# A change to a kernel

A Trainium2 kernel in Tile for eight cores. Each change is traced through the code before it is run; then its result is given, and at the end why.

## The inputs

From the reference program:

~~~python
kernel_name = 'mk_flamingo_gated_d1_seqx_r4_076500'
~~~

The reference program's inputs, by name, type and shape, before any split over the cores:

~~~text
x: bfloat16 [4, 512, 1024]
ctx_4096: bfloat16 [4, 64, 1024]
g_xattn: bfloat16 [1]
g_ffn: bfloat16 [1]
L0_xattn_Wq: bfloat16 [1024, 1024]
L0_xattn_bq: bfloat16 [1024]
L0_xattn_Wk: bfloat16 [1024, 1024]
L0_xattn_bk: bfloat16 [1024]
L0_ffn_weight: bfloat16 [1024, 1024]
L0_ffn_bias: bfloat16 [1024]
L0_ffn_gate_w: bfloat16 [8, 1024]
L0_ffn_in_channel_scale: bfloat16 [8, 1024]
L0_ffn_out_channel_scale: bfloat16 [8, 1024]
~~~

## The kernel

This version passes the check below.

~~~python
import math
from concourse import bass, mybir
from concourse.libnrt import (
    PhysicalAddress,
    get_dma_mask_from_physical,
    logical_to_physical_core_id,
)
from concourse.masks import make_identity
BF = mybir.dt.bfloat16
F32 = mybir.dt.float32
ACTF = mybir.ActivationFunctionType
ALU = mybir.AluOpType
AX = mybir.AxisListType
POOL, SP = mybir.EngineType.Pool, mybir.EngineType.SP
ENGINES = {POOL, SP, mybir.EngineType.PE, mybir.EngineType.DVE, mybir.EngineType.Activation}
D = 1024
NC8 = D // 128
EPS = 1e-5
def input_shard_spec():
    return {
        "x": ("core_a", ("core_b", "hbm"), None),
        "ctx_4096": ("core_a", None, None),
        "L0_xattn_Wq": (("core_b", "hbm"), None),
        "L0_xattn_Wk": (("core_b", "hbm"), None),
        "L0_xattn_bq": (("core_b", "hbm"),),
        "L0_xattn_bk": (("core_b", "hbm"),),
    }
def _rank(arm, r):
    base = arm.logical - arm.logical % 8
    return PhysicalAddress.from_phys(logical_to_physical_core_id(base + r, 0))
def kernel(tc, ins, outs):
    nc = tc.nc
    with tc.sbuf_pool(name="sb", bufs=1) as P, tc.psum_pool(name="ps", bufs=1) as PS:
        with tc.manual_schedule(engines=ENGINES):
            _body(tc, nc, P, PS, ins, outs[0])
def _body(tc, nc, P, PS, ins, out):
    x, ctx = ins["x"], ins["ctx_4096"]
    wq, wk = ins["L0_xattn_Wq"], ins["L0_xattn_Wk"]
    bq, bk = ins["L0_xattn_bq"], ins["L0_xattn_bk"]
    w = ins["L0_ffn_weight"]
    V, S, T, G = nc.vector, nc.scalar, nc.tensor, nc.gpsimd
    J = range(2)
    def sb(name, shape, dt=BF):
        return P.tile(shape, dt, name=name)
    def ps(tag, shape, dt, bufs):
        return PS.tile(shape, dt, name=tag, tag=tag, bufs=bufs)
    def big():
        return ps("b", [128, 512], F32, 5)
    def trp(tag="b", bufs=5):
        return ps(tag, [128, 1024], BF, bufs)
    def after(inst, dep, why):
        tc.add_manual_dep(inst.ins, dep.ins.name,
                          mybir.DependencyInfo(mybir.DependencyClass.Sync, mybir.DependencyReason.DATA), reason=why)
    ctxn = sb("ctxn", [128, D])
    nc.sync.dma_start(out=ctxn[:], in_=ctx[:, :, :].rearrange("b p d -> (b p) d"))
    wkn = sb("wkn", [128, 2, D])
    for dc in J:
        nc.sync.dma_start(out=wkn[:, dc, :], in_=wk[dc * 128:(dc + 1) * 128, :])
    xn = [sb(f"xn{j}", [128, D]) for j in J]
    wqs = sb("wqs", [128, 2, D])
    bkc = sb("bkc", [128, 2])
    bqc = sb("bqc", [128, 2])
    gg = sb("gg", [128, 2])
    gate = sb("gate", [8, D])
    mhalf = sb("mhalf", [128, 2], F32)
    V.memset(mhalf[:], -0.5)
    scr = sb("scr", [128, 2], F32)
    S.activation(scr[:], mhalf[:], ACTF.Exp)
    S.dma_start(out=gate[:], in_=ins["L0_ffn_gate_w"][:, :])
    S.dma_start(out=gg[:, 0:1], in_=ins["g_xattn"][:].unsqueeze(0).to_broadcast([128, 1]))
    S.dma_start(out=gg[:, 1:2], in_=ins["g_ffn"][:].unsqueeze(0).to_broadcast([128, 1]))
    with nc.allow_non_contiguous_dma(reason="256 bias elements"):
        S.dma_start(out=bkc[:], in_=bk[:].rearrange("(c p) -> p c", p=128))
        S.dma_start(out=bqc[:], in_=bq[:].rearrange("(c p) -> p c", p=128))
    ident = sb("ident", [128, 128])
    make_identity(nc, ident[:])
    warm = sb("warm", [128, 512])
    V.memset(warm[:], 0.0)
    onec = sb("onec", [128, 128])
    V.memset(onec[:], 1.0)
    io = sb("io", [128, 2, D])
    V.memset(io[:], 0.0)
    ctxb = sb("ctxb", [128, 2, D])
    V.memset(ctxb[:], 0.0)
    BROW = (64, 0)
    at = [sb(f"at{j}", [128, 128]) for j in J]
    e2 = [sb(f"e2{j}", [128, 128]) for j in J]
    r2m = [sb(f"r2m{j}", [128, 72]) for j in J]
    aT = [sb(f"aT{j}", [128, 128]) for j in J]
    for t in at + e2 + aT:
        V.memset(t[:], 0.0)
    def filler(n):
        wp = big()
        for _ in range(n):
            i = T.matmul(wp[:], warm[:, 0:128], warm[:], start=True, stop=True)
        return i
    wl = filler(5)
    d = nc.sync.dma_start(out=wqs[:], in_=wq[:, :].rearrange("(c p) d -> p c d", p=128))
    after(d, wl, "the entry barrier goes first")
    nc.sync.dma_start(out=xn[0][:], in_=x[0])
    wn = [sb(f"wn{i}", [128, D]) for i in J]
    wno = sb("wno", [128, D])
    wnh = sb("wnh", [128, 512])
    for arm in tc.SwitchCoreId([SP], n=128):
        g = arm.logical % 4
        nc.sync.dma_start(out=wno[:], in_=w[(4 + g) * 128:(5 + g) * 128, :])
        nc.sync.dma_start(out=wnh[:], in_=w[(2 + g % 2) * 128:(3 + g % 2) * 128, g // 2 * 512:g // 2 * 512 + 512])
    nc.sync.dma_start(out=xn[1][:], in_=x[1])
    nc.sync.dma_start(out=io[0:8, 0, :], in_=ins["L0_ffn_in_channel_scale"][:, :])
    nc.sync.dma_start(out=io[0:8, 1, :], in_=ins["L0_ffn_out_channel_scale"][:, :])
    part = [sb(f"part{j}", [128, 4, 144]) for j in J]
    rs = [sb(f"rs{j}", [128, 4, 144]) for j in J]
    msum = [sb(f"msum{j}", [128, 144]) for j in J]
    mf = [sb(f"mf{j}", [128, 4, 144]) for j in J]
    PIECES = [(j, lo, lo + 256) for j in J for lo in range(0, D, 256)]
    every = [sb(f"every{i}", [128, 8, hi - lo]) for i, (j, lo, hi) in enumerate(PIECES)]
    sA = sb("sA", [128, 2, NC8, 128])
    sH = sb("sH", [128, 4, 4, 128])
    sB = sb("sB", [128, 4, NC8, 128])
    shared = [t[:] for t in rs + mf + every] + [sB[:], sH[:]]
    with tc.collective(replica_groups=[list(range(8))], shared_outs=shared, sems=6 + 2 * len(PIECES)) as cc:
        def transposed(src, *tag):
            tp = trp(*tag)
            for c in range(NC8):
                T.transpose(tp[:, c * 128:(c + 1) * 128], src[:, c * 128:(c + 1) * 128], ident[:])
            return tp[:].rearrange("p (c k) -> p c k", k=128)
        def transposed2(dst, src):
            for h in J:
                evac(dst, halfway(src, h), h)
        def halfway(src, h):
            tp = trp()
            for k in range(4):
                c = h * 4 + k
                T.transpose(tp[:, k * 128:(k + 1) * 128], src[:, c * 128:(c + 1) * 128], ident[:])
            return tp[:, 0:512].rearrange("p (c k) -> p c k", k=128)
        def evac(dst, tpv, h):
            if h == 0:
                S.activation(dst[:, 0:4, :], tpv, ACTF.Copy)
            else:
                V.tensor_copy(dst[:, 4:8, :], tpv)
        PT = sb("PT", [128, NC8, 144])
        transposed2(PT[:, :, 8:136], ctxn)
        wkT = [sb(f"wkT{dc}", [128, NC8, 128]) for dc in J]
        for dc in J:
            transposed2(wkT[dc], wkn[:, dc, :])
        bkf = sb("bkf", [128, 2], F32)
        G.tensor_copy(bkf[:], bkc[:])
        bqb = sb("bqb", [128, 2, 128])
        G.tensor_copy(bqb[:], bqc[:].unsqueeze(2).to_broadcast([128, 2, 128]))
        tg = sb("tg", [128, 2], F32)
        S.activation(tg[:], gg[:], ACTF.Tanh)
        kT = sb("kT", [128, 2, 128])
        kfirst = None
        for dc in J:
            kps = big()
            for c in range(NC8):
                i = T.matmul(kps[:, 0:128], wkT[dc][:, c, :], PT[:, c, 8:136], start=c == 0, stop=c == NC8 - 1)
                kfirst = kfirst or i
            V.tensor_scalar(kT[:, dc, :], kps[:, 0:128], bkf[:, dc:dc + 1], None, ALU.add)
        cmp_ = big()
        for c in range(NC8):
            T.matmul(cmp_[:, 0:1], PT[:, c, 8:136], onec[:, 0:1], start=c == 0, stop=c == NC8 - 1)
        gtp = trp()
        for c in range(NC8):
            T.transpose(gtp[:, c * 8:(c + 1) * 8], gate[:, c * 128:(c + 1) * 128], ident[0:8, 0:8])
        gv = gtp[:, 0:64].rearrange("p (c e) -> p c e", e=8)
        V.tensor_copy(PT[:, :, 0:8], gv)
        V.tensor_copy(PT[:, :, 136:144], gv)
        ncm = sb("ncm", [128, 1], F32)
        V.tensor_scalar(ncm[:], cmp_[:, 0:1], -1.0 / D, None, ALU.mult)
        ctxc = sb("ctxc", [128, D])
        parts = []
        for j in J:
            for h in J:
                mps = big()
                for k in range(4):
                    c = h * 4 + k
                    for dc in range(2):
                        T.matmul(mps[:, k * 64:(k + 1) * 64], wqs[:, dc, c * 128:(c + 1) * 128],
                                 kT[:, dc, j * 64:(j + 1) * 64], start=dc == 0, stop=dc == 1)
                o = part[j][:, 2 * h:2 * h + 2, 0:128]
                mv_ = mps[:, 0:256].rearrange("p (q c) -> p q c", q=2)
                if h == 1 and j == 0:
                    V.tensor_copy(o, mv_)
                else:
                    S.activation(o, mv_, ACTF.Copy)
            cps = big()
            for dc in range(2):
                T.matmul(cps[:, 0:64], bqb[:, dc, :], kT[:, dc, j * 64:(j + 1) * 64], start=dc == 0, stop=dc == 1)
            parts.append(S.activation(part[j][:, :, 128:144], cps[:, 0:64].rearrange("p (q c) -> p q c", q=4),
                                      ACTF.Copy, scale=1.0 / 32.0))
        for i in J:
            d = nc.sync.dma_start(out=wn[i][:], in_=w[i * 128:(i + 1) * 128, :])
            after(d, parts[0], "weights travel behind the exchange")
        def loads(dep):
            for j in J:
                d = nc.sync.dma_start(out=ctxb[j * 64:j * 64 + 64, j, :], in_=ctx[j])
                after(d, dep, "these travel behind the exchange")
                nc.sync.dma_start(out=ctxb[BROW[j]:BROW[j] + 1, j, :], in_=ins["L0_ffn_bias"][:].unsqueeze(0))
        for arm in tc.SwitchCoreId([POOL], n=128):
            me = arm.logical % 8
            for j in J:
                cc.remote_dma_fused([bass.RemoteDMATransfer(
                    dma_engine_mask=0xF << (4 * q), srcs=[part[j][:, q, :]],
                    dsts=[bass.Dst(rs[j][:, me % 4, :], rid=_rank(arm, me - me % 4 + q).rid,
                                   pnc=_rank(arm, me - me % 4 + q).pnc, write_sem=cc.sems[j].sem)])
                    for q in range(4)])
        for j in J:
            cc.wait_inc(cc.sems[j], 16, acquire=[rs[j][:]])
        def rsum(j):
            rp = big()
            for k in range(4):
                T.matmul(rp[:, 0:144], ident[:], rs[j][:, k, :], start=k == 0, stop=k == 3)
            mcopy = S.activation(msum[j][:], rp[:, 0:144], ACTF.Copy)
            if j == 0:
                loads(mcopy)
        def gather4(*moves):
            for arm in tc.SwitchCoreId([POOL], n=128):
                me = arm.logical % 8
                for src, dst, sem in moves:
                    cc.remote_dma_fused([bass.RemoteDMATransfer(
                        dma_engine_mask=0xFFFF, srcs=[src[:]],
                        dsts=[bass.Dst(dst[:, me % 4], rid=_rank(arm, me ^ dx).rid, pnc=_rank(arm, me ^ dx).pnc,
                                       write_sem=sem.sem) for dx in range(4)])])
            for src, dst, sem in moves:
                cc.wait_inc(sem, 64, acquire=[dst[:]])
        xcT = [sb(f"xcT{j}", [128, NC8, 128]) for j in J]
        vv = sb("vv", [128, 2], F32)
        v1e = sb("v1e", [128, 2], F32)
        r1 = sb("r1", [128, 2], F32)
        st = [sb(f"st{j}", [128, 2, 6], F32) for j in J]
        mv = [sb(f"mv{j}", [128, 2], F32) for j in J]
        xc = [sb(f"xc{j}", [128, D]) for j in J]
        def bn(j, h):
            V.bn_stats(st[j][:, h, :], xn[j][:, h * 512:(h + 1) * 512])
        def aggr(j):
            V.bn_aggr(mv[j][:], st[j][:])
        def center(j):
            V.tensor_scalar(xc[j][:], xn[j][:], mv[j][:, 0:1], None, ALU.subtract)
        def vstat(j):
            V.tensor_scalar(vv[:, j:j + 1], mv[j][:, 1:2], EPS, 1024.0, ALU.add, ALU.mult)
            G.tensor_tensor(r1[:, j:j + 1], vv[:, j:j + 1], mhalf[:, 0:1], ALU.pow)
        def veps(j):
            V.tensor_scalar(v1e[:, j:j + 1], mv[j][:, 1:2], EPS, None, ALU.add)
        us = [None, None]
        def uxc(j):
            us[j] = ps("u", [128, 512], F32, 1)
            for c in range(NC8):
                T.matmul(us[j][:, 0:72], xcT[j][:, c, :], PT[:, c, j * 72:j * 72 + 72], start=c == 0, stop=False)
        CE = [(slice(8, 72), slice(0, 8)), (slice(0, 64), slice(64, 72))]
        rowb = sb("rowb", [128, 144], F32)
        def gates():
            for j in J:
                G.tensor_copy(at[j][:, BROW[j]:BROW[j] + 1], tg[:, 1:2])
        def rowsums():
            sums = big()
            for c in range(NC8):
                T.matmul(sums[:, 0:144], onec[:], PT[:, c, :], start=c == 0, stop=c == NC8 - 1)
            return sums
        def grams():
            gram = big()
            for c in range(NC8):
                T.matmul(gram[:, 0:144], PT[:, c, 8:136], PT[:, c, :], start=c == 0, stop=c == NC8 - 1)
            return gram
        def gram1(j):
            gw = slice(j * 72, j * 72 + 72)
            V.scalar_tensor_tensor(r2m[j][:], rowb[:, gw], ncm[:], gram[:, gw], ALU.mult, ALU.add)
        def gram2(j):
            V.tensor_scalar(r2m[j][:, CE[j][0]], r2m[j][:, CE[j][0]], 0.5, None, ALU.mult)
        tps = {}
        def signT(i):
            tps[i] = transposed(wn[i], "sg", 2)
        def sign(i):
            S.activation(sA[:, i], tps[i], ACTF.Sign)
        sown = sb("sown", [128, NC8, 128])
        shalf = sb("shalf", [128, 4, 128])
        def signown():
            S.activation(sown[:], transposed(wno, "sg", 2), ACTF.Sign)
        def halfT():
            tps["h"] = tp = trp("sg", 2)
            for c in range(4):
                T.transpose(tp[:, c * 128:(c + 1) * 128], wnh[:, c * 128:(c + 1) * 128], ident[:])
        def signhalf():
            S.activation(shalf[:], tps["h"][:, 0:512].rearrange("p (c k) -> p c k", k=128), ACTF.Sign)
        eps, s, nm, e1, es, v2, ls, eT, q, r2, cf, yT, zT, xb, os, aps, aTb = ([None, None] for _ in range(17))
        def scores(j):
            s[j] = big()
            for c in range(NC8):
                T.matmul(s[j][:, 0:64], xcT[j][:, c, :], mf[j][:, c // 2, (c % 2) * 64:(c % 2) * 64 + 64],
                         start=c == 0, stop=c == NC8 - 1)
        def soft1(j):
            sp_ = s[j]
            s[j] = sb(f"s{j}", [128, 64], F32)
            V.scalar_tensor_tensor(s[j][:].rearrange("p (q c) -> p q c", q=4),
                                   sp_[:, 0:64].rearrange("p (q c) -> p q c", q=4), r1[:, j:j + 1],
                                   mf[j][:, :, 128:144], ALU.mult, ALU.add)
        def soft2(j):
            smax(j)
            sexp(j)
        def smax(j):
            nm[j] = sb(f"nm{j}", [128, 1], F32)
            V.tensor_reduce(nm[j][:], s[j][:], AX.X, ALU.max, negate=True)
        def sexp(j):
            e1[j] = sb(f"e1{j}", [128, 64], F32)
            es[j] = sb(f"es{j}", [128, 1], F32)
            S.activation(e1[j][:], s[j][:], ACTF.Exp, bias=nm[j][:], accum_out=es[j][:])
        def soft3(j):
            V.reciprocal(es[j][:], es[j][:])
        def soft4(j):
            V.tensor_scalar(at[j][:, j * 64:j * 64 + 64], e1[j][:], es[j][:], tg[:, 0:1], ALU.mult, ALU.mult)
        def attend(j):
            tp = trp()
            T.transpose(tp[:, 0:128], at[j][:], ident[:])
            aps[j] = tp
        def attend2(j):
            o, i = aT[j][j * 64:j * 64 + 64, :], aps[j][j * 64:j * 64 + 64, 0:128]
            if j == 0:
                V.tensor_copy(o, i)
            else:
                S.activation(o, i, ACTF.Copy)
        def attend3(j):
            aTb[j] = sb(f"aTb{j}", [128, 128])
            S.activation(aTb[j][:], aps[j][:, 0:128], ACTF.Copy)
        def router1(j):
            router1a(j)
            router1b(j)
        def router1a(j):
            T.matmul(us[j][:, 0:72], aT[j][:], r2m[j][:], start=False, stop=True)
        def router1b(j):
            u = us[j]
            dj = sb(f"dj{j}", [128, 64], F32)
            v2[j] = sb(f"v2{j}", [128, 1], F32)
            V.scalar_tensor_tensor(dj[:], u[:, CE[j][0]], 2.0 / D, at[j][:, j * 64:j * 64 + 64], ALU.mult, ALU.mult,
                                   accum_out=v2[j][:])
            nl = sb(f"nl{j}", [128, 1], F32)
            V.tensor_reduce(nl[:], u[:, CE[j][1]], AX.X, ALU.max, negate=True)
            V.tensor_scalar(v2[j][:], v2[j][:], v1e[:, j:j + 1], EPS, ALU.add, ALU.max)
            r2[j] = sb(f"r2{j}", [128, 1], F32)
            G.tensor_tensor(r2[j][:], v2[j][:], mhalf[:, 0:1], ALU.pow)
            ls[j] = sb(f"ls{j}", [128, 8], F32)
            V.tensor_scalar(ls[j][:], u[:, CE[j][1]], nl[:], None, ALU.add)
        def router2(j):
            q[j] = sb(f"q{j}", [128, 1], F32)
            S.activation(e2[j][:, 0:8], ls[j][:], ACTF.Exp, scale=r2[j][:], accum_out=q[j][:])
        def route(j):
            tp = trp()
            T.transpose(tp[:, 0:128], e2[j][:], ident[:])
            eps[j] = tp
        def route2(j):
            tp = eps[j]
            eT[j] = sb(f"eT{j}", [128, 128])
            V.tensor_copy(eT[j][:], tp[:, 0:128])
        def coef(j):
            coef1(j)
            coef2(j)
            coef3(j)
        def coef1(j):
            V.reciprocal(q[j][:], q[j][:])
        def coef2(j):
            V.tensor_tensor(q[j][:], q[j][:], q[j][:], ALU.mult)
        def coef3(j):
            cf[j] = sb(f"cf{j}", [128, 1], F32)
            V.tensor_scalar(cf[j][:], q[j][:], r2[j][:], tg[:, 1:2], ALU.mult, ALU.mult)
        yps, ips = {}, {}
        def ypart(j, hf):
            yT[j] = yT[j] or sb(f"yT{j}", [128, NC8, 128])
            h4 = slice(hf * 4, (hf + 1) * 4)
            yp = big()
            yps[j, hf] = yp
            whole = j == 0
            if whole:
                T.matmul(yp[:], ident[:], xcT[j][:, h4, :].rearrange("p c t -> p (c t)"), start=True, stop=False)
            for k in range(4):
                c = hf * 4 + k
                T.matmul(yp[:, k * 128:(k + 1) * 128], ctxc[:, c * 128:(c + 1) * 128], aT[j][:],
                         start=not whole, stop=k == 3 or not whole)
        def yevac(j, hf):
            src = yps[j, hf][:].rearrange("p (c t) -> p c t", t=128)
            dst = yT[j][:, hf * 4:(hf + 1) * 4, :]
            S.activation(dst, src, ACTF.Copy)
        def yadd(j, hf):
            dst = yT[j][:, hf * 4:(hf + 1) * 4, :]
            V.tensor_tensor(dst, dst, xcT[j][:, hf * 4:(hf + 1) * 4, :], ALU.add)
        xps, ops = {}, {}
        def resid(j, hf):
            resid1(j, hf)
            resid2(j, hf)
        def resid1(j, hf):
            xb[j] = xb[j] or sb(f"xb{j}", [128, D])
            cl = slice(hf * 512, (hf + 1) * 512)
            xps[j, hf] = xp = big()
            if j == 0:
                T.matmul(xp[:], ident[:], xn[j][:, cl], start=True, stop=False)
        def resid2(j, hf):
            cl = slice(hf * 512, (hf + 1) * 512)
            xp = xps[j, hf]
            T.matmul(xp[:], aTb[j][:], ctxb[:, j, cl], start=j == 1, stop=True)
        def rescopy(j, hf):
            cl = slice(hf * 512, (hf + 1) * 512)
            xp = xps[j, hf]
            if j == 0:
                S.activation(xb[j][:, cl], xp[:], ACTF.Copy)
            else:
                V.tensor_tensor(xb[j][:, cl], xp[:], xn[j][:, cl], ALU.add)
        def scaled(j, hf):
            zT[j] = zT[j] or sb(f"zT{j}", [128, NC8, 128])
            ip = big()
            for k in range(4):
                c = hf * 4 + k
                T.matmul(ip[:, k * 128:(k + 1) * 128], io[:, 0, c * 128:(c + 1) * 128], eT[j][:], start=True, stop=True)
            ips[j, hf] = ip
        def zevac(j, hf):
            ip = ips[j, hf]
            V.tensor_tensor(zT[j][:, hf * 4:(hf + 1) * 4, :], ip[:].rearrange("p (c t) -> p c t", t=128),
                            yT[j][:, hf * 4:(hf + 1) * 4, :], ALU.mult)
        def oscale(j, hf):
            os[j] = os[j] or sb(f"os{j}", [128, D])
            cl = slice(hf * 512, (hf + 1) * 512)
            op = big()
            T.matmul(op[:], eT[j][:], io[:, 1, cl], start=True, stop=True)
            ops[j, hf] = op
        def oscopy(j, hf):
            cl = slice(hf * 512, (hf + 1) * 512)
            op = ops[j, hf]
            S.activation(os[j][:, cl], op[:], ACTF.Copy)
        fins, fps, tms = {}, {}, {}
        def ffn(i):
            j, lo, hi = PIECES[i]
            n = hi - lo
            fp = big()
            fps[i] = fp
            for c in range(NC8):
                if lo < 256:
                    sx = sA[:, lo // 128:hi // 128, c, :]
                elif lo < 512:
                    sx = sH[:, c // 4 * 2:c // 4 * 2 + 2, c % 4, :]
                else:
                    sx = sB[:, lo // 128 - 4:hi // 128 - 4, c, :]
                T.matmul(fp[:, 0:n], zT[j][:, c, :], sx, start=c == 0, stop=c == NC8 - 1)
        def fout(i):
            j, lo, hi = PIECES[i]
            n = hi - lo
            fp = fps[i]
            tm = sb(f"tm{i}", [128, n])
            V.scalar_tensor_tensor(tm[:], fp[:, 0:n], cf[j][:], os[j][:, lo:hi], ALU.mult, ALU.mult)
            tms[i] = tm
        def fadd(i):
            j, lo, hi = PIECES[i]
            n = hi - lo
            tm = tms[i]
            fin = sb(f"fin{i}", [128, n])
            V.tensor_tensor(fin[:], tm[:], xb[j][:, lo:hi], ALU.add)
            fins[i] = fin
        def sends(pieces):
            for arm in tc.SwitchCoreId([POOL], n=128):
                me = arm.logical % 8
                root = _rank(arm, 0)
                mask = [get_dma_mask_from_physical(_rank(arm, r).phys, root.phys) for r in range(8)]
                for i in pieces:
                    near, far = cc.sems[6 + 2 * i:8 + 2 * i]
                    if me:
                        cc.remote_dma(every[i][:, me, :], fins[i][:], remote_sem=far if me > 3 else near,
                                      pid=root.pnc, routing_id=root.rid, dma_engine_mask=mask[me])
                    else:
                        cc.wait_inc(near, sum(m.bit_count() for m in mask[1:4]), acquire=[every[i][:, 1:4, :]])
                        cc.wait_inc(far, sum(m.bit_count() for m in mask[4:]), acquire=[every[i][:, 4:8, :]])
        gates()
        V.tensor_scalar(ctxc[:], ctxn[:], ncm[:], None, ALU.add)
        bn(0, 0)
        bn(0, 1)
        signown()
        halfT()
        gram = grams()
        aggr(0)
        rsum(0)
        gather4((msum[0], mf[0], cc.sems[2]))
        signhalf()
        sums = rowsums()
        S.activation(rowb[:], sums[:, 0:144], ACTF.Copy)
        center(0)
        vstat(0)
        veps(0)
        bn(1, 0)
        xt0 = [halfway(xc[0], h) for h in J]
        evac(xcT[0], xt0[0], 0)
        gram1(0)
        evac(xcT[0], xt0[1], 1)
        rsum(1)
        gather4((msum[1], mf[1], cc.sems[3]), (shalf, sH, cc.sems[5]), (sown, sB, cc.sems[4]))
        signT(0)
        sign(0)
        bn(1, 1)
        scores(0)
        uxc(0)
        signT(1)
        aggr(1)
        soft1(0)
        smax(0)
        sexp(0)
        sign(1)
        center(1)
        vstat(1)
        soft3(0)
        soft4(0)
        gram2(0)
        gram1(1)
        xt1 = [halfway(xc[1], h) for h in J]
        attend(0)
        attend2(0)
        evac(xcT[1], xt1[0], 0)
        evac(xcT[1], xt1[1], 1)
        attend3(0)
        router1(0)
        ypart(0, 0)
        yevac(0, 0)
        scores(1)
        ypart(0, 1)
        uxc(1)
        soft1(1)
        smax(1)
        router2(0)
        sexp(1)
        route(0)
        yevac(0, 1)
        resid(0, 0)
        route2(0)
        soft3(1)
        coef1(0)
        soft4(1)
        gram2(1)
        coef2(0)
        rescopy(0, 0)
        scaled(0, 0)
        scaled(0, 1)
        zevac(0, 0)
        zevac(0, 1)
        attend(1)
        attend2(1)
        attend3(1)
        oscale(0, 0)
        oscopy(0, 0)
        router1a(1)
        resid1(0, 1)
        veps(1)
        router1b(1)
        router2(1)
        coef3(0)
        ffn(0)
        resid2(0, 1)
        rescopy(0, 1)
        ffn(1)
        fout(0)
        fadd(0)
        route(1)
        oscale(0, 1)
        oscopy(0, 1)
        ypart(1, 0)
        ypart(1, 1)
        route2(1)
        fout(1)
        fadd(1)
        yevac(1, 0)
        yevac(1, 1)
        ffn(2)
        coef(1)
        scaled(1, 0)
        scaled(1, 1)
        yadd(1, 0)
        fout(2)
        yadd(1, 1)
        fadd(2)
        zevac(1, 0)
        zevac(1, 1)
        ffn(3)
        fout(3)
        fadd(3)
        oscale(1, 0)
        oscopy(1, 0)
        resid(1, 0)
        rescopy(1, 0)
        ffn(4)
        fout(4)
        fadd(4)
        ffn(5)
        oscale(1, 1)
        oscopy(1, 1)
        resid(1, 1)
        fout(5)
        fadd(5)
        rescopy(1, 1)
        ffn(6)
        fout(6)
        fadd(6)
        ffn(7)
        fout(7)
        fadd(7)
        sends(range(len(PIECES)))
        for arm in tc.SwitchCoreId([SP], n=128):
            for i, (j, lo, hi) in enumerate(PIECES):
                fin, ev = fins[i], every[i]
                if arm.logical % 8 == 0:
                    nc.sync.dma_start(out=out[j, 0:128, lo:hi], in_=fin[:])
                    nc.sync.dma_start(out=out[j, 128:512, lo:hi].rearrange("(q p) d -> p q d", p=128), in_=ev[:, 1:4, :])
                    nc.sync.dma_start(out=out[2 + j, :, lo:hi].rearrange("(q p) d -> p q d", p=128), in_=ev[:, 4:8, :])
~~~

## The check

Each version is built for the chip and then run in the instruction-level simulator with its race detector on. The run must end, and the outputs must be finite and agree with the reference within bounds. A version can fail by a data race, a semaphore race, a deadlock, NaN or inf, wrong values, a read of memory that it has not written, or a refusal by the build. The simulator fills memory that was never written with NaN and refuses most reads of bytes that still belong to an earlier tile. Tile gives a tile its slot at its first write; tiles of one tag take their slots in the order in which the code first writes them, while other ready work may be reordered; a deadlock over slots is found when the kernel is built. The race detector takes semaphore waits and drains, with what follows from them, as order. Queue order serves between TensorE's matmuls and transposes, except in the row-tile case below; on another engine it does not order a compute instruction's write after an earlier compute instruction's read, whatever the distance. It also counts as data races, when nothing orders them, two engines on one PSUM bank and 32-partition quadrant, reads included; two matmuls from different row tiles of one tiling mode into one bank and quadrant; and two Pool instructions in which different Q7 cores both read or both write the same 16 partitions, the cores being counted from each operand's start partition. A wait on an engine's compute instruction covers its earlier compute instructions. Most reads of SBUF or PSUM bytes last written under another tensor's name are refused, padding included.

## Change 1, to the kernel above

~~~diff
--- before.py
+++ after.py
@@ -94,20 +94,18 @@
         for _ in range(n):
             i = T.matmul(wp[:], warm[:, 0:128], warm[:], start=True, stop=True)
         return i
-    wl = filler(5)
-    d = nc.sync.dma_start(out=wqs[:], in_=wq[:, :].rearrange("(c p) d -> p c d", p=128))
-    after(d, wl, "the entry barrier goes first")
+    filler(3)
     nc.sync.dma_start(out=xn[0][:], in_=x[0])
+    for h in J:
+        cl = slice(h * 512, (h + 1) * 512)
+        nc.sync.dma_start(out=wqs[:, :, cl], in_=wq[:, cl].rearrange("(c p) d -> p c d", p=128))
+    nc.sync.dma_start(out=xn[1][:], in_=x[1])
     wn = [sb(f"wn{i}", [128, D]) for i in J]
     wno = sb("wno", [128, D])
     wnh = sb("wnh", [128, 512])
     for arm in tc.SwitchCoreId([SP], n=128):
         g = arm.logical % 4
-        nc.sync.dma_start(out=wno[:], in_=w[(4 + g) * 128:(5 + g) * 128, :])
         nc.sync.dma_start(out=wnh[:], in_=w[(2 + g % 2) * 128:(3 + g % 2) * 128, g // 2 * 512:g // 2 * 512 + 512])
-    nc.sync.dma_start(out=xn[1][:], in_=x[1])
-    nc.sync.dma_start(out=io[0:8, 0, :], in_=ins["L0_ffn_in_channel_scale"][:, :])
-    nc.sync.dma_start(out=io[0:8, 1, :], in_=ins["L0_ffn_out_channel_scale"][:, :])
     part = [sb(f"part{j}", [128, 4, 144]) for j in J]
     rs = [sb(f"rs{j}", [128, 4, 144]) for j in J]
     msum = [sb(f"msum{j}", [128, 144]) for j in J]
@@ -138,6 +136,24 @@
                 S.activation(dst[:, 0:4, :], tpv, ACTF.Copy)
             else:
                 V.tensor_copy(dst[:, 4:8, :], tpv)
+        xcT = [sb(f"xcT{j}", [128, NC8, 128]) for j in J]
+        vv = sb("vv", [128, 2], F32)
+        v1e = sb("v1e", [128, 2], F32)
+        r1 = sb("r1", [128, 2], F32)
+        st = [sb(f"st{j}", [128, 2, 6], F32) for j in J]
+        mv = [sb(f"mv{j}", [128, 2], F32) for j in J]
+        xc = [sb(f"xc{j}", [128, D]) for j in J]
+        def bn(j, h):
+            V.bn_stats(st[j][:, h, :], xn[j][:, h * 512:(h + 1) * 512])
+        def aggr(j):
+            V.bn_aggr(mv[j][:], st[j][:])
+        def center(j):
+            V.tensor_scalar(xc[j][:], xn[j][:], mv[j][:, 0:1], None, ALU.subtract)
+        def vstat(j):
+            V.tensor_scalar(vv[:, j:j + 1], mv[j][:, 1:2], EPS, 1024.0, ALU.add, ALU.mult)
+            G.tensor_tensor(r1[:, j:j + 1], vv[:, j:j + 1], mhalf[:, 0:1], ALU.pow)
+        def veps(j):
+            V.tensor_scalar(v1e[:, j:j + 1], mv[j][:, 1:2], EPS, None, ALU.add)
         PT = sb("PT", [128, NC8, 144])
         transposed2(PT[:, :, 8:136], ctxn)
         wkT = [sb(f"wkT{dc}", [128, NC8, 128]) for dc in J]
@@ -147,8 +163,6 @@
         G.tensor_copy(bkf[:], bkc[:])
         bqb = sb("bqb", [128, 2, 128])
         G.tensor_copy(bqb[:], bqc[:].unsqueeze(2).to_broadcast([128, 2, 128]))
-        tg = sb("tg", [128, 2], F32)
-        S.activation(tg[:], gg[:], ACTF.Tanh)
         kT = sb("kT", [128, 2, 128])
         kfirst = None
         for dc in J:
@@ -156,7 +170,12 @@
             for c in range(NC8):
                 i = T.matmul(kps[:, 0:128], wkT[dc][:, c, :], PT[:, c, 8:136], start=c == 0, stop=c == NC8 - 1)
                 kfirst = kfirst or i
-            V.tensor_scalar(kT[:, dc, :], kps[:, 0:128], bkf[:, dc:dc + 1], None, ALU.add)
+            if dc == 0:
+                S.activation(kT[:, dc, :], kps[:, 0:128], ACTF.Identity, bias=bkf[:, dc:dc + 1])
+                bn(0, 0)
+            else:
+                V.tensor_scalar(kT[:, dc, :], kps[:, 0:128], bkf[:, dc:dc + 1], None, ALU.add)
+                bn(0, 1)
         cmp_ = big()
         for c in range(NC8):
             T.matmul(cmp_[:, 0:1], PT[:, c, 8:136], onec[:, 0:1], start=c == 0, stop=c == NC8 - 1)
@@ -164,10 +183,11 @@
         for c in range(NC8):
             T.transpose(gtp[:, c * 8:(c + 1) * 8], gate[:, c * 128:(c + 1) * 128], ident[0:8, 0:8])
         gv = gtp[:, 0:64].rearrange("p (c e) -> p c e", e=8)
-        V.tensor_copy(PT[:, :, 0:8], gv)
-        V.tensor_copy(PT[:, :, 136:144], gv)
+        S.activation(PT[:, :, 0:8], gv, ACTF.Copy)
+        S.activation(PT[:, :, 136:144], gv, ACTF.Copy)
+        tg = sb("tg", [128, 2], F32)
+        S.activation(tg[:], gg[:], ACTF.Tanh)
         ncm = sb("ncm", [128, 1], F32)
-        V.tensor_scalar(ncm[:], cmp_[:, 0:1], -1.0 / D, None, ALU.mult)
         ctxc = sb("ctxc", [128, D])
         parts = []
         for j in J:
@@ -189,14 +209,17 @@
                 T.matmul(cps[:, 0:64], bqb[:, dc, :], kT[:, dc, j * 64:(j + 1) * 64], start=dc == 0, stop=dc == 1)
             parts.append(S.activation(part[j][:, :, 128:144], cps[:, 0:64].rearrange("p (q c) -> p q c", q=4),
                                       ACTF.Copy, scale=1.0 / 32.0))
+        for arm in tc.SwitchCoreId([SP], n=128):
+            g = arm.logical % 4
+            d = nc.sync.dma_start(out=wno[:], in_=w[(4 + g) * 128:(5 + g) * 128, :])
+            after(d, parts[1], "these travel behind the exchange")
         for i in J:
-            d = nc.sync.dma_start(out=wn[i][:], in_=w[i * 128:(i + 1) * 128, :])
-            after(d, parts[0], "weights travel behind the exchange")
-        def loads(dep):
-            for j in J:
-                d = nc.sync.dma_start(out=ctxb[j * 64:j * 64 + 64, j, :], in_=ctx[j])
-                after(d, dep, "these travel behind the exchange")
-                nc.sync.dma_start(out=ctxb[BROW[j]:BROW[j] + 1, j, :], in_=ins["L0_ffn_bias"][:].unsqueeze(0))
+            nc.sync.dma_start(out=wn[i][:], in_=w[i * 128:(i + 1) * 128, :])
+        nc.sync.dma_start(out=io[0:8, 0, :], in_=ins["L0_ffn_in_channel_scale"][:, :])
+        nc.sync.dma_start(out=io[0:8, 1, :], in_=ins["L0_ffn_out_channel_scale"][:, :])
+        for j in J:
+            nc.sync.dma_start(out=ctxb[j * 64:j * 64 + 64, j, :], in_=ctx[j])
+            nc.sync.dma_start(out=ctxb[BROW[j]:BROW[j] + 1, j, :], in_=ins["L0_ffn_bias"][:].unsqueeze(0))
         for arm in tc.SwitchCoreId([POOL], n=128):
             me = arm.logical % 8
             for j in J:
@@ -211,9 +234,7 @@
             rp = big()
             for k in range(4):
                 T.matmul(rp[:, 0:144], ident[:], rs[j][:, k, :], start=k == 0, stop=k == 3)
-            mcopy = S.activation(msum[j][:], rp[:, 0:144], ACTF.Copy)
-            if j == 0:
-                loads(mcopy)
+            S.activation(msum[j][:], rp[:, 0:144], ACTF.Copy)
         def gather4(*moves):
             for arm in tc.SwitchCoreId([POOL], n=128):
                 me = arm.logical % 8
@@ -224,24 +245,6 @@
                                        write_sem=sem.sem) for dx in range(4)])])
             for src, dst, sem in moves:
                 cc.wait_inc(sem, 64, acquire=[dst[:]])
-        xcT = [sb(f"xcT{j}", [128, NC8, 128]) for j in J]
-        vv = sb("vv", [128, 2], F32)
-        v1e = sb("v1e", [128, 2], F32)
-        r1 = sb("r1", [128, 2], F32)
-        st = [sb(f"st{j}", [128, 2, 6], F32) for j in J]
-        mv = [sb(f"mv{j}", [128, 2], F32) for j in J]
-        xc = [sb(f"xc{j}", [128, D]) for j in J]
-        def bn(j, h):
-            V.bn_stats(st[j][:, h, :], xn[j][:, h * 512:(h + 1) * 512])
-        def aggr(j):
-            V.bn_aggr(mv[j][:], st[j][:])
-        def center(j):
-            V.tensor_scalar(xc[j][:], xn[j][:], mv[j][:, 0:1], None, ALU.subtract)
-        def vstat(j):
-            V.tensor_scalar(vv[:, j:j + 1], mv[j][:, 1:2], EPS, 1024.0, ALU.add, ALU.mult)
-            G.tensor_tensor(r1[:, j:j + 1], vv[:, j:j + 1], mhalf[:, 0:1], ALU.pow)
-        def veps(j):
-            V.tensor_scalar(v1e[:, j:j + 1], mv[j][:, 1:2], EPS, None, ALU.add)
         us = [None, None]
         def uxc(j):
             us[j] = ps("u", [128, 512], F32, 1)
@@ -465,51 +468,52 @@
                         cc.wait_inc(near, sum(m.bit_count() for m in mask[1:4]), acquire=[every[i][:, 1:4, :]])
                         cc.wait_inc(far, sum(m.bit_count() for m in mask[4:]), acquire=[every[i][:, 4:8, :]])
         gates()
-        V.tensor_scalar(ctxc[:], ctxn[:], ncm[:], None, ALU.add)
-        bn(0, 0)
-        bn(0, 1)
-        signown()
         halfT()
-        gram = grams()
+        signhalf()
         aggr(0)
+        center(0)
+        vstat(0)
+        V.tensor_scalar(ncm[:], cmp_[:, 0:1], -1.0 / D, None, ALU.mult)
+        xt0 = [halfway(xc[0], h) for h in J]
+        evac(xcT[0], xt0[0], 0)
+        evac(xcT[0], xt0[1], 1)
         rsum(0)
         gather4((msum[0], mf[0], cc.sems[2]))
-        signhalf()
+        bn(1, 0)
+        bn(1, 1)
+        aggr(1)
         sums = rowsums()
         S.activation(rowb[:], sums[:, 0:144], ACTF.Copy)
-        center(0)
-        vstat(0)
-        veps(0)
-        bn(1, 0)
-        xt0 = [halfway(xc[0], h) for h in J]
-        evac(xcT[0], xt0[0], 0)
-        gram1(0)
-        evac(xcT[0], xt0[1], 1)
+        center(1)
+        vstat(1)
+        gram = grams()
         rsum(1)
         gather4((msum[1], mf[1], cc.sems[3]), (shalf, sH, cc.sems[5]), (sown, sB, cc.sems[4]))
+        gram1(0)
+        gram1(1)
+        xt1 = [halfway(xc[1], h) for h in J]
+        evac(xcT[1], xt1[0], 0)
+        evac(xcT[1], xt1[1], 1)
+        gram2(0)
+        gram2(1)
+        veps(0)
+        veps(1)
+        scores(0)
+        uxc(0)
+        signown()
+        soft1(0)
+        smax(0)
+        V.tensor_scalar(ctxc[:], ctxn[:], ncm[:], None, ALU.add)
+        sexp(0)
         signT(0)
         sign(0)
-        bn(1, 1)
-        scores(0)
-        uxc(0)
         signT(1)
-        aggr(1)
-        soft1(0)
-        smax(0)
-        sexp(0)
-        sign(1)
-        center(1)
-        vstat(1)
         soft3(0)
         soft4(0)
-        gram2(0)
-        gram1(1)
-        xt1 = [halfway(xc[1], h) for h in J]
         attend(0)
         attend2(0)
-        evac(xcT[1], xt1[0], 0)
-        evac(xcT[1], xt1[1], 1)
         attend3(0)
+        sign(1)
         router1(0)
         ypart(0, 0)
         yevac(0, 0)
@@ -527,7 +531,6 @@
         soft3(1)
         coef1(0)
         soft4(1)
-        gram2(1)
         coef2(0)
         rescopy(0, 0)
         scaled(0, 0)
@@ -541,7 +544,6 @@
         oscopy(0, 0)
         router1a(1)
         resid1(0, 1)
-        veps(1)
         router1b(1)
         router2(1)
         coef3(0)
~~~

### Trace

1. Hunks in the diff's order, without judgement.
   - Entry: `filler(5)` becomes `filler(3)`. The `after` on the `wqs` load goes and that load becomes two column halves. `xn[1]` moves up. The `wno` and `io` loads leave this place.
   - The tiles `xcT`, `vv`, `v1e`, `r1`, `st`, `mv`, `xc` and the helpers `bn` to `veps` move above `PT`.
   - `tg` moves below the gate copies. `kT[:, 0]` is evacuated by Scalar with `Identity` and a bias. `bn(0, 0)` and `bn(0, 1)` are placed in the K loop.
   - The two gate copies into `PT` go from Vector to Scalar. The write of `ncm` moves to the main sequence.
   - The `wno` load waits on `parts[1]`. The `wn`, `io` and `ctxb` loads follow it on SP. `loads` is removed from `rsum`.
   - The main sequence is reordered: `halfT`, `signhalf`, `aggr`, `center`, `ncm`, `xt0`, `grams`, `gram1`, `gram2`, `veps`, `ctxc`, `signown` and `signT` all take new places (tags "b" with 5 buffers, "sg" with 2).

2. Entry loads. The two `wqs` halves cover columns 0 to 511 and 512 to 1023 of both `dc` rows, [128, 2, 512] on each side. The first consumer is `mps` with `wqs[:, dc, c*128:...]`: c=0..3 lies in half 0 and c=4..7 in half 1. Every column is written before use, and Tile supplies the wait. The removed `after` only delayed a load, so no data edge goes with it.

3. Scalar evacuation of K. `S.activation(kT[:, dc, :], kps[:, 0:128], ACTF.Identity, bias=bkf[:, dc:dc + 1])` reads fp32 PSUM, takes a [128,1] fp32 SBUF bias and writes SBUF. The Trainium skill's ScalarE page gives func(scale*in+bias) with a per-partition pointer bias, so the operands are legal. `bkf` is written by Pool earlier in the code.

4. Early statistics. `bn(0,0)` and `bn(0,1)` write both halves of `st[0]` from `xn[0]`, loaded above. `aggr(0)` comes later. `mv`, `xc` and `vv` are written before they are read: aggr, center, vstat. `mhalf` was memset at the top. For j=1 the order `bn(1,0)`, `bn(1,1)`, `aggr(1)`, `center(1)`, `vstat(1)` also holds.

5. Could the delayed `ncm` hold a "b" slot in a cycle? `cmp_` stays live until `V.tensor_scalar(ncm[:], cmp_...)`. The later "b" tiles are gtp, mps(0,0), mps(0,1), cps(0), then mps(1,0), the fifth after it, which in strict rotation would wait for that read. Vector's instructions ahead of it are the `kT` add, `bn`, the j=0,h=1 part copy, `aggr(0)`, `center(0)` and the add in `vstat(0)`. They need kps, xn[0] and mps(0,1), all earlier than mps(1,0). Pool's power op in `vstat` does not feed `ncm`. No cycle arises.

6. `gates()` reads `tg`, which is written by the Tanh after the gate copies and before the main sequence. `gram1(0)` and `gram1(1)` read `rowb`, `ncm` and `gram`, all written above them. `gram2(j)` follows `gram1(j)`. `veps(1)` follows `aggr(1)`. `ctxc` is written after `soft1(0)`/`smax(0)`, and its first read is in `ypart(0, 0)`, later.

7. "sg" has two buffers. Its tiles are now, in order, halfT, signown, signT(0), signT(1). Each is consumed by one Sign: `signhalf` first, then `signown`, `sign(0)`, `sign(1)`. The third reuses halfT's slot, already released; the fourth needs the read in `signown`, which is earlier on Scalar. This closes.

8. What do the gathers send? The first sends `msum[0]`, written by `rsum(0)` just above. The second is `gather4((msum[1], mf[1], cc.sems[3]), (shalf, sH, cc.sems[5]), (sown, sB, cc.sems[4]))`. `msum[1]` comes from `rsum(1)`, the line above. `shalf` comes from `signhalf()`, now at the head.

9. And `sown`? Its only writer is `S.activation(sown[:], transposed(wno, "sg", 2), ACTF.Sign)` inside `signown()`. Before the change that call stood ahead of `halfT()` and both gathers. After it, the call stands after `gram1`, `xt1`, `gram2`, `veps`, `scores(0)` and `uxc(0)`, hence after the second gather. Its definition alone writes nothing, and no memset touches `sown`: the memset list is `at + e2 + aT` plus warm, onec, io, ctxb, mhalf.

10. Does anything make the send wait for the later Sign? Tile's edges run from earlier accesses to later ones in the traced code. At `srcs=[src[:]]` with src=`sown` there is no earlier write, so no read-after-write edge exists; the later Sign gets only a write-after-read edge behind the send. With me=0, core 0's DMA reads 128 partitions by 1024 bf16 elements of `sown` and writes `sB[:, 0]` on cores 0 to 3. Middle core me=2 fills `sB[:, 2]`, and me=7 fills `sB[:, 3]` on cores 4 to 7. All eight sources are unwritten. A tile gets its slot at its first write, so at this read it has none from any write.

11. Could the semaphores stop the run first? `cc.wait_inc(sem, 64, ...)` is met by four transfers of 16 whatever their contents, so the wait does not hang. Neither the first gather nor the part exchange depends on `sown`. If the unwritten bytes did travel, they would reach `ffn(2)` and `ffn(3)` through `sB` (lo=512 and 768) as NaN, but the unwritten read itself comes first.

12. Weighing: the read of `sown` ahead of its only write is certain on every schedule and every core, and it precedes any NaN in an output. A builder that rejects a read of an unwritten tile is the alternative form of the same fault. The other moved pieces closed. The forecast is a failure by a read of never-written memory, at the second gather.

Verdict before the run: it reads memory that it has not written, or goes out of bounds (chance of passing: 3 in 100).

### Result

The version read memory that it had not written, or went out of bounds.

~~~text
concourse.bass_interp.WorkerFailure: Worker process crashed during simulation: 1 (exit code 1), 2 (exit code 1), 3 (exit code 1), 4 (exit code 1), 5 (exit code 1), 6 (exit code 1), 7 (exit code 1), 8 (exit code 1)
Worker 1 raised RuntimeError: Attempt to read data for sbuf tensor sown_859 (id: 74) accessed memory that's uninitialized
(The other workers' errors are in this exception's `raised`, and on stderr.)
~~~

## Trying a fix

Steps 8 to 10 already found this fault. Worker 1's message names `sown_859`, the tile whose only write is in `signown()`, moved behind the `gather4` that sends it. A send of `sown` placed after that call supplies the order, keeps the late Sign, and leaves `msum[1]` and `shalf` in the earlier gather.

~~~diff
--- before.py
+++ after.py
@@ -489,5 +489,5 @@
         gram = grams()
         rsum(1)
-        gather4((msum[1], mf[1], cc.sems[3]), (shalf, sH, cc.sems[5]), (sown, sB, cc.sems[4]))
+        gather4((msum[1], mf[1], cc.sems[3]), (shalf, sH, cc.sems[5]))
         gram1(0)
         gram1(1)
@@ -502,4 +502,5 @@
         uxc(0)
         signown()
+        gather4((sown, sB, cc.sems[4]))
         soft1(0)
         smax(0)
~~~

The Sign now precedes the send of `sown`, and `ffn(2)` still comes after the wait on `sB`. Slot `cc.sems[4]` keeps its four transfers and count of 64. The new Pool switch waits for Scalar and for TensorE past `scores(0)`, which needs only the first gather, sent earlier, so no cycle appears. The "b" and "sg" rotations are unchanged. What remains is a fault in the other reordered pieces, hidden because the run stopped early. Chance of passing: 88 in 100.

The patched version passed the check.

The pass confirms that the send of `sown` after `signown()` reads written bytes, and it accepts the change's other moves taken together, though none was tested alone; the patched version was not run on a chip. The patch cures the fault and keeps every line that the change moved. It gives up the single Pool block for the three moves: later Pool work, such as the power in `router1b(0)`, now stands behind a block that waits for the Sign. A call of `signown()` ahead of the second `gather4` would also put the write before the send, but it would take back the late Sign.

## Why change 1 failed

The code's trace order decides: Tile draws a read-after-write edge only from a write that stands earlier in the code. `cc.wait_inc(sem, 64, ...)` guards later accesses of the acquired `sB`, not the source `sown`. In the original passing kernel the early `signown()` protected the same send.

A chip would be harmed too, though this was not run: each core would send whatever its `sown` bytes held, and `ffn(2)`, `ffn(3)`, `ffn(6)` and `ffn(7)` multiply by `sB`.

The trace in hindsight. Step 9 decided it by listing the writers of `sown` against the second gather, and step 10 showed that no edge could put the later Sign first. The recounts hold: `cmp_` is followed by gtp, mps(0,0), mps(0,1), cps(0), then mps(1,0), the fifth after it; 128 by 1024 elements leave each core; four increments of 16 make 64. Step 11 names two of the four pieces that read `sB`, which is incomplete but not wrong. The message settles step 12's doubt whether the build would refuse first: simulation began. The patched version's pass keeps the moves of steps 2 to 7, so the check accepts them.

To carry over. When a change postpones a producer call such as `signown()`, search for every read of its output, a send that takes it as a source included, and confirm that the write still stands ahead of that read in the code; a receive count on the destination does not protect the source.
